# A change to a kernel

A Trainium2 kernel in Tile for eight cores. Each change is traced through the code before it is run; then its result is given, and at the end why.

## The inputs

From the reference program:

~~~python
kernel_name = 'mk_adj_preln_d2_adj_r2_287347'
_drawn_inputs = setup_float32
def setup_float32(seed: int=0):
    np.random.seed(seed)
    _w = jnp.asarray
    def _rec_inputs():
        import jax
        import jax.numpy as jnp
        _gk = jax.random.key(0)
        x = -0.0005207 + 1.001 * jax.random.normal(jax.random.fold_in(_gk, 1), (4096, 128), jnp.float32)
        _w = (1.0 + jnp.arange(4096, dtype=jnp.float32)) ** (-0.5)
        _w = _w / _w.mean()
        _pij = jnp.clip(0.000488281 * _w[:, None] * _w[None, :], 0.0, 1.0)
        _a = jax.random.uniform(jax.random.fold_in(_gk, 2), (4096, 4096)) < _pij
        _af = _a.astype(jnp.float32)
        adj = _af
        return (x, adj)
    x, adj = _rec_inputs()
    def _L0_gnn_setup():
        import jax, jax.numpy as jnp
        import numpy as np
        NEG_INF = -9000000000000000.0
        NEG_SLOPE = 0.2
        key = jax.random.key(0)
        k1, k2, k3, k4 = jax.random.split(key, 4)
        N, d_in, d_out = (4096, 128, 128)
        x = jax.random.normal(k1, (N, d_in), dtype=jnp.float32)
        adj = jax.random.randint(k2, (N, N), 0, 2).astype(jnp.float32)
        W = jax.random.normal(k3, (d_in, d_out), dtype=jnp.float32) * (1.0 / np.sqrt(d_in))
        a = jax.random.normal(k4, (2 * d_out,), dtype=jnp.float32) * (1.0 / np.sqrt(2 * d_out))
        return {'x': x, 'adj': adj, 'W': W, 'a': a}
    _L0_gnn_all = _L0_gnn_setup()
    _L0_gnn_in = {k: v for k, v in _L0_gnn_all.items() if k in ('W', 'a')}
    del _L0_gnn_all
    def _L1_gnn_setup():
        import jax, jax.numpy as jnp
        import numpy as np
        N = 4096
        D = 128
        CUTOFF = 1.0
        MU = 1.0
        SIGMA = 0.5
        def sensitivity(r, mu, sigma):
            return jnp.exp(-(1.0 / r - 1.0 / mu) ** 2 / (2.0 * sigma * sigma))
        key = jax.random.key(0)
        k_z, k_d, k_w = jax.random.split(key, 3)
        z = jax.random.normal(k_z, (N, D), dtype=jnp.float32)
        dist_matrix = jax.random.uniform(k_d, (N, N), dtype=jnp.float32) * 2.0 + 0.05
        W = jax.random.normal(k_w, (D, D), dtype=jnp.float32)
        B = jnp.zeros((D,), dtype=jnp.float32)
        return {'z': z, 'dist_matrix': dist_matrix, 'W': W, 'B': B}
    _L1_gnn_all = _L1_gnn_setup()
    _L1_gnn_in = {k: v for k, v in _L1_gnn_all.items() if k in ('W', 'B')}
    del _L1_gnn_all
    return {'x': x, 'adj': adj, 'L0_gnn_W': _L0_gnn_in['W'], 'L0_gnn_a': _L0_gnn_in['a'], 'L1_gnn_W': _L1_gnn_in['W'], 'L1_gnn_B': _L1_gnn_in['B']}
def setup_float32(seed=0):
    import zlib
    import numpy as np
    out = dict(_drawn_inputs(seed))
    spreads = {'L1_gnn_B': (0.0, 0.1)}
    factors = {}
    for name, (base, spread) in spreads.items():
        noise = np.random.default_rng([zlib.crc32(name.encode()), seed]).standard_normal(out[name].shape)
        drawn = base * np.exp(spread * noise) if base else spread * noise
        out[name] = jnp.asarray(drawn.astype(out[name].dtype))
    for name, factor in factors.items():
        out[name] = (out[name] * factor).astype(out[name].dtype)
    return out
def setup_inputs():
    return {k: jnp.asarray(v).astype(jnp.bfloat16) for k, v in setup_float32(0).items()}
~~~

## The kernel

This version passes the check below.

~~~python
import math
from concourse import bass, mybir
from concourse.libnrt import PhysicalAddress, get_dma_mask_from_physical, logical_to_physical_core_id
BF = mybir.dt.bfloat16
F32 = mybir.dt.float32
F16 = mybir.dt.float16
I16 = mybir.dt.int16
ALU = mybir.AluOpType
ACT = mybir.ActivationFunctionType
ENG = mybir.EngineType
RG = [list(range(8))]
CORES = ("core_a", "core_b", "hbm")
EPS = 1e-5
NEG10 = -14080
PAY = 130
WARM = 8
NEWT_CLAMP, NEWT_C, NEWT_S = -14976, 8.53125, 0.05505395
DERF = math.sqrt(math.pi) / 2
LN_EXP_SET = 6
def input_shard_spec():
    return {"x": (CORES, None), "adj": (CORES, None)}
def after(tc, ins, dep):
    tc.add_manual_dep(
        ins.ins, dep.ins.name,
        mybir.DependencyInfo(mybir.DependencyClass.Sync, mybir.DependencyReason.DATA), reason="dma order",
    )
def kernel(tc, ins, outs):
    nc = tc.nc
    x, adj, W0, a0, W1, B1 = (ins[k] for k in ("x", "adj", "L0_gnn_W", "L0_gnn_a", "L1_gnn_W", "L1_gnn_B"))
    out = outs[0]
    pid = nc.sync.partition_id()
    with (
        tc.sbuf_pool(name="const", bufs=1) as cp,
        tc.sbuf_pool(name="big", bufs=1) as bp,
        tc.sbuf_pool(name="work", bufs=2) as wp,
        tc.psum_pool(name="rtr", bufs=2) as rtp,
        tc.psum_pool(name="mtr", bufs=2) as mtp,
        tc.psum_pool(name="acc", bufs=1) as accp,
        tc.psum_pool(name="small", bufs=1) as smp,
        tc.manual_schedule(engines={ENG.DVE, ENG.Activation, ENG.PE, ENG.SP}),
    ):
        x_sb = cp.tile([128, 4, 128], BF, name="x_sb")
        nc.sync.dma_start(out=x_sb[:], in_=x[:, :].rearrange("(p b) d -> p b d", b=4))
        w0_sb = cp.tile([128, 128], BF, name="w0_sb")
        nc.scalar.dma_start(out=w0_sb[:], in_=W0[:, :])
        a_bc = cp.tile([128, 256], BF, name="a_bc")
        nc.sync.dma_start(out=a_bc[:], in_=a0[:].unsqueeze(0).to_broadcast([128, 256]))
        nc.scalar.add_instruction(
            mybir.InstLoadActFuncSet(
                name=nc.get_next_instruction_name(), act_func_set_id=LN_EXP_SET, engine=ENG.Activation, ins=[], outs=[]
            )
        )
        adj_sb = bp.tile([128, 8, 4, 512], BF, name="adj_sb")
        adj_v = adj[:, :].rearrange("(p b) (c j) -> c p b j", b=4, c=8)
        for c in range(3):
            nc.sync.dma_start(out=adj_sb[:, c], in_=adj_v[c])
        ident = cp.tile([128, 128], BF, name="ident")
        nc.gpsimd.memset(ident[:], 0.0)
        nc.gpsimd.affine_select(
            out=ident[:], in_=ident[:], compare_op=ALU.not_equal, fill=1.0, base=0,
            pattern=[[-1, 128]], channel_multiplier=1,
        )
        mhalf = cp.tile([128, 4], F32, name="mhalf")
        nc.vector.memset(mhalf[:], -0.5)
        ones = cp.tile([128, 128], BF, name="ones")
        nc.vector.memset(ones[:], 1.0)
        m_sb = bp.tile([128, 8, 4, 512], BF, name="m_sb")
        yT = bp.tile([128, 32, 512], F16, name="yT")
        wT = yT[:].bitcast(BF)
        def tiles(src, c, h, pool):
            pt = pool.tile([128, 2, 4, 128], BF, name="tr")
            for u in range(2):
                for ib in range(4):
                    blk = src[:, c, ib].rearrange("p (q e) -> p e q", e=4)[:, 2 * h + u]
                    nc.tensor.transpose(pt[:, u, ib], blk, ident[:])
            return pt[:].rearrange("p u b i -> p (u b i)")
        def mask(c):
            nc.vector.tensor_scalar(out=m_sb[:, c], in0=adj_sb[:, c], scalar1=0.0, scalar2=None, op0=ALU.is_gt)
        def ln(c, halves=(0, 1)):
            for h in halves:
                jt = 4 * c + 2 * h
                nc.scalar.activation(
                    out=yT[:, jt:jt + 2].rearrange("p u i -> p (u i)"),
                    in_=tiles(adj_sb, c, h, rtp), func=ACT.Ln, bias=1e-18,
                )
        def clip(c):
            ysl = yT[:, 4 * c:4 * c + 4]
            nc.vector.tensor_scalar(
                out=ysl.bitcast(I16), in0=ysl.bitcast(I16), scalar1=NEG10, scalar2=None, op0=ALU.min
            )
        def exp(c):
            ysl = yT[:, 4 * c:4 * c + 4]
            nc.scalar.activation(out=ysl, in_=ysl, func=ACT.Exp, scale=-1.0)
        def derf(c):
            nc.scalar.activation(
                out=wT[:, 4 * c:4 * c + 4], in_=yT[:, 4 * c:4 * c + 4],
                func=ACT.Derivative_Erf, scale=math.sqrt(2.0), bias=-math.sqrt(2.0),
            )
        ident16 = cp.tile([128, 128], F16, name="ident16")
        nc.gpsimd.tensor_copy(ident16[:], ident[:])
        nu, ne = {}, {}
        def newt_a(c):
            nu[c] = cp.tile([128, 4, 512], BF, name=f"nu{c}")
            ne[c] = cp.tile([128, 4, 512], F16, name=f"ne{c}")
            nc.vector.tensor_scalar(
                out=nu[c][:].bitcast(I16), in0=adj_sb[:, c].bitcast(I16), scalar1=-1.0, scalar2=float(NEWT_CLAMP),
                op0=ALU.mult, op1=ALU.min,
            )
            for h in range(2):
                hs = slice(2 * h, 2 * h + 2)
                nc.gpsimd.tensor_tensor(out=ne[c][:, hs], in0=adj_sb[:, c, hs], in1=nu[c][:, hs], op=ALU.mult)
        def newt_b(c):
            for h in range(2):
                e = ne[c][:, 2 * h:2 * h + 2]
                nc.gpsimd.tensor_scalar(out=e, in0=e, scalar1=1.0, scalar2=NEWT_C, op0=ALU.mult, op1=ALU.add)
                nc.gpsimd.tensor_tensor(out=e, in0=e, in1=nu[c][:, 2 * h:2 * h + 2], op=ALU.mult)
                nc.gpsimd.tensor_scalar(out=e, in0=e, scalar1=NEWT_S, scalar2=1.0, op0=ALU.mult, op1=ALU.add)
        def newt_c(c):
            v = ne[c][:].bitcast(I16)
            nc.vector.tensor_scalar(out=v, in0=v, scalar1=NEG10, scalar2=None, op0=ALU.min)
        def newt_t(c, pool):
            pts = []
            for h in range(2):
                pt = pool.tile([128, 2, 4, 128], F16, name="tr")
                for u in range(2):
                    for ib in range(4):
                        blk = ne[c][:, ib].rearrange("p (q e) -> p e q", e=4)[:, 2 * h + u]
                        nc.tensor.transpose(pt[:, u, ib], blk, ident16[:])
                pts.append(pt[:].rearrange("p u b i -> p (u b i)"))
            return pts
        def newt_w(c, pts):
            for h in range(2):
                jt = 4 * c + 2 * h
                nc.scalar.activation(
                    out=wT[:, jt:jt + 2].rearrange("p u i -> p (u i)"), in_=pts[h],
                    func=ACT.Derivative_Erf, scale=math.sqrt(2.0),
                )
        st0 = cp.tile([128, 4, 6], F32, name="st0")
        mv0 = cp.tile([128, 4, 2], F32, name="mv0")
        rs0 = cp.tile([128, 4], F32, name="rs0")
        for b in range(4):
            nc.vector.bn_stats(st0[:, b], x_sb[:, b])
        for b in range(4):
            nc.vector.bn_aggr(mv0[:, b], st0[:, b])
        nc.scalar.activation(out=rs0[:], in_=mv0[:, :, 1], func=ACT.Ln, bias=EPS)
        nc.scalar.activation(out=rs0[:], in_=rs0[:], func=ACT.Exp, scale=-0.5)
        wa = cp.tile([128, 2], F32, name="wa")
        junk = cp.tile([128, 2, 128], F32, name="junk")
        for k in range(2):
            nc.vector.scalar_tensor_tensor(
                out=junk[:, k], in0=w0_sb[:], scalar=1.0, in1=a_bc[:, k * 128:(k + 1) * 128],
                op0=ALU.mult, op1=ALU.mult, accum_out=wa[:, k:k + 1],
            )
        hn0 = cp.tile([128, 4, 128], BF, name="hn0")
        for b in range(4):
            nc.vector.tensor_scalar(
                out=hn0[:, b], in0=x_sb[:, b], scalar1=mv0[:, b, 0:1], scalar2=rs0[:, b:b + 1],
                op0=ALU.subtract, op1=ALU.mult,
            )
        pt0 = mtp.tile([128, 4, 128], BF, name="tr")
        for b in range(4):
            nc.tensor.transpose(pt0[:, b], hn0[:, b], ident[:])
        wab = cp.tile([128, 2], BF, name="wab")
        nc.vector.tensor_copy(wab[:], wa[:])
        wsrc = cp.tile([128, 128], BF, name="wsrc")
        nc.vector.tensor_scalar(out=wsrc[:], in0=ones[:], scalar1=wa[:, 0:1], scalar2=None, op0=ALU.mult)
        hT = cp.tile([128, 4, 128], BF, name="hT")
        nc.vector.tensor_scalar(out=hT[:], in0=pt0[:], scalar1=0.0, scalar2=None, op0=ALU.max)
        sd = mtp.tile([128, 4, 2], F32, name="tr")
        for b in range(4):
            nc.tensor.matmul(sd[:, b], lhsT=hT[:, b], rhs=wab[:], start=(b == 0), stop=(b == 3))
        wh = smp.tile([128, 4, 128], F32, name="wh")
        for b in range(4):
            nc.tensor.matmul(wh[:, b], lhsT=hT[:, b], rhs=w0_sb[:], start=(b == 0), stop=(b == 3))
        s_ps = smp.tile([128, 512], F32, name="s_ps")
        nc.tensor.matmul(s_ps[:], lhsT=wsrc[:], rhs=hT[:].rearrange("p b i -> p (b i)"), start=True, stop=True)
        F_own = cp.tile([128, 4], F32, name="F_own")
        Q_own = cp.tile([128, 4], F32, name="Q_own")
        d_own = cp.tile([128, 4], F32, name="d_own")
        D_bc = cp.tile([128, 512], BF, name="D_bc")
        mine = cp.tile([128, 4, PAY], BF, name="mine")
        nc.scalar.activation(out=F_own[:], in_=sd[:, :, 1], func=ACT.Exp, scale=0.2)
        nc.scalar.activation(out=mine[:, :, 128], in_=sd[:, :, 1], func=ACT.Exp, scale=0.2)
        nc.scalar.activation(out=mine[:, :, 129], in_=sd[:, :, 1], func=ACT.Exp, scale=0.8)
        mask(0)
        sent = nc.vector.tensor_tensor(
            out=mine[:, :, 0:128], in0=wh[:], in1=F_own[:].unsqueeze(2).to_broadcast([128, 4, 128]), op=ALU.mult
        )
        every = cp.tile([128, 8, 4, PAY], BF, name="every")
        ev_f = every[:].rearrange("p r b f -> p r (b f)")
        with tc.collective(replica_groups=RG, shared_outs=[ev_f], sems=1) as cc:
            inc = cc.remote_dma_broadcast_einops(
                ev_f, mine[:].rearrange("p b f -> p (b f)"), remote_sem=cc.sems[0], repeat="R p f -> S p R f"
            )
            cc.wait_inc(cc.sems[0], inc, acquire=[ev_f])
        w1_sb = cp.tile([128, 128], BF, name="w1_sb")
        after(tc, nc.sync.dma_start(out=w1_sb[:], in_=W1[:, :]), sent)
        nc.sync.dma_start(out=adj_sb[:, 3], in_=adj_v[3])
        dgl = cp.tile([128, 4], BF, name="dgl")
        with nc.allow_non_contiguous_dma(reason="diagonal"):
            nc.sync.dma_start(
                out=dgl[:].unsqueeze(2),
                in_=bass.AP(tensor=adj.tensor if hasattr(adj, "tensor") else adj, offset=pid * 512,
                            ap=[[4 * 4096 + 4, 128], [4097, 4], [1, 1]]),
            )
        for c in range(4, 8):
            nc.sync.dma_start(out=adj_sb[:, c], in_=adj_v[c])
        b_bc = cp.tile([128, 128], BF, name="b_bc")
        nc.sync.dma_start(out=b_bc[:], in_=B1[:].unsqueeze(0).to_broadcast([128, 128]))
        h2 = cp.tile([128, 4, PAY], BF, name="h2")
        nc.gpsimd.memset(h2[:, :, 128:130], 1.0)
        nc.scalar.activation(out=Q_own[:], in_=sd[:, :, 1], func=ACT.Exp, scale=0.8)
        nc.scalar.activation(out=d_own[:], in_=sd[:, :, 0], func=ACT.Exp, scale=-0.8)
        nc.scalar.activation(out=D_bc[:], in_=s_ps[:], func=ACT.Exp, scale=-0.8)
        gq = cp.tile([128, 4], F32, name="gq")
        cd = cp.tile([128, 4], F32, name="cd")
        cdiag = cp.tile([128, 4, 128], BF, name="cdiag")
        acc = [accp.tile([128, 2, 129], F32, name=f"acc{g}") for g in range(2)]
        gts, mts = {}, {}
        def mtr(t):
            mts[t] = [tiles(m_sb, t, h, mtp) for h in range(2)]
        def vec(t, between=None):
            gts[t] = wp.tile([128, 4, 512], BF, name="gt")
            for u in range(4):
                nc.vector.tensor_scalar(
                    out=gts[t][:, u], in0=D_bc[:], scalar1=every[:, t, u, 129:130], scalar2=None, op0=ALU.max
                )
            if between is not None:
                between()
            for h in range(2):
                g2 = gts[t][:, 2 * h:2 * h + 2].rearrange("p u i -> p (u i)")
                nc.vector.tensor_tensor(out=g2, in0=g2, in1=mts[t][h], op=ALU.mult)
        def amm(t, blocks=range(4)):
            for u in range(4):
                for b in blocks:
                    nc.tensor.matmul(
                        acc[b // 2][:, b % 2], lhsT=gts[t][:, u, b * 128:(b + 1) * 128], rhs=every[:, t, u, 0:129],
                        start=(t == 0 and u == 0 and b % 2 == 0), stop=(t == 7 and u == 3 and b % 2 == 1),
                    )
        ln(0)
        mask(1)
        newt_a(1)
        mask(2)
        ln(2)
        mtr(0)
        nc.vector.tensor_tensor(out=gq[:], in0=Q_own[:], in1=d_own[:], op=ALU.max)
        clip(0)
        exp(0)
        vec(0)
        mtr(1)
        amm(0)
        clip(2)
        exp(2)
        newt_b(1)
        mask(3)
        newt_a(3)
        nc.vector.scalar_tensor_tensor(out=cd[:], in0=dgl[:], scalar=0.0, in1=gq[:], op0=ALU.is_le, op1=ALU.mult)
        newt_b(3)
        for b in range(4):
            nc.gpsimd.tensor_scalar(out=cdiag[:, b], in0=ident[:], scalar1=cd[:, b:b + 1], scalar2=None, op0=ALU.mult)
        ln(4)
        vec(1)
        mtr(2)
        amm(1)
        mask(4)
        ln(5)
        vec(2, lambda: clip(4))
        exp(4)
        mtr(3)
        amm(2)
        mask(5)
        ln(6)
        vec(3, lambda: clip(5))
        exp(5)
        mtr(4)
        amm(3)
        ln(7)
        mask(6)
        vec(4, lambda: clip(6))
        exp(6)
        mtr(5)
        amm(4)
        mask(7)
        vec(5, lambda: clip(7))
        exp(7)
        mtr(6)
        amm(5)
        vec(6)
        mtr(7)
        amm(6)
        for b in range(4):
            nc.tensor.matmul(acc[b // 2][:, b % 2], lhsT=cdiag[:, b], rhs=mine[:, b, 0:129], start=False, stop=False)
        vec(7)
        newt_c(1)
        for g in range(2):
            amm(7, (2 * g, 2 * g + 1))
        npt = {1: newt_t(1, rtp)}
        for c in (0, 2, 4, 5, 6, 7):
            derf(c)
        newt_w(1, npt[1])
        warm = smp.tile([128, 512], F32, name="s_ps")
        for k in range(WARM):
            nc.tensor.matmul(
                warm[:], lhsT=ident[:], rhs=D_bc[:], start=(k == 0), stop=(k == WARM - 1)
            )
        x1 = cp.tile([128, 4, 128], F32, name="x1")
        rinv = cp.tile([128, 4], F32, name="rinv")
        r1 = cp.tile([128, 4, 128], BF, name="r1")
        st1 = cp.tile([128, 4, 6], F32, name="st1")
        mv1 = cp.tile([128, 4, 2], F32, name="mv1")
        ve1 = cp.tile([128, 4], F32, name="ve1")
        rs1 = cp.tile([128, 4], F32, name="rs1")
        h2s = [cp.tile([128, 8, 2, PAY], BF, name=f"h2s{g}") for g in range(2)]
        h2f = [t[:].rearrange("p r b f -> p r (b f)") for t in h2s]
        GS = [slice(0, 2), slice(2, 4)]
        with tc.collective(replica_groups=RG, shared_outs=h2f, sems=2) as cc:
            for g in range(2):
                nc.vector.reciprocal(rinv[:, GS[g]], acc[g][:, :, 128])
                for b in (2 * g, 2 * g + 1):
                    nc.vector.scalar_tensor_tensor(
                        out=x1[:, b], in0=acc[g][:, b % 2, 0:128], scalar=rinv[:, b:b + 1], in1=x_sb[:, b],
                        op0=ALU.mult, op1=ALU.add,
                    )
                for b in (2 * g, 2 * g + 1):
                    nc.vector.bn_stats(st1[:, b], x1[:, b])
                for b in (2 * g, 2 * g + 1):
                    nc.vector.bn_aggr(mv1[:, b], st1[:, b])
                nc.vector.tensor_scalar(out=ve1[:, GS[g]], in0=mv1[:, GS[g], 1], scalar1=EPS, scalar2=None, op0=ALU.add)
                nc.gpsimd.tensor_tensor(out=rs1[:, GS[g]], in0=ve1[:, GS[g]], in1=mhalf[:, GS[g]], op=ALU.pow)
            incs = []
            for g in range(2):
                for b in (2 * g, 2 * g + 1):
                    nc.vector.tensor_scalar(
                        out=r1[:, b], in0=x1[:, b], scalar1=mv1[:, b, 0:1], scalar2=rs1[:, b:b + 1],
                        op0=ALU.subtract, op1=ALU.mult,
                    )
                nc.vector.tensor_scalar(out=h2[:, GS[g], 0:128], in0=r1[:, GS[g]], scalar1=0.0, scalar2=None, op0=ALU.max)
                incs.append(cc.remote_dma_broadcast_einops(
                    h2f[g], h2[:, GS[g]].rearrange("p b f -> p (b f)"), remote_sem=cc.sems[g], repeat="R p f -> S p R f"
                ))
            for g in range(2):
                cc.wait_inc(cc.sems[g], incs[g], acquire=[h2f[g]])
        newt_c(3)
        npt[3] = newt_t(3, mtp)
        newt_w(3, npt[3])
        bsc = cp.tile([128, 128], F32, name="bsc")
        nc.vector.tensor_scalar(out=bsc[:], in0=b_bc[:], scalar1=DERF, scalar2=None, op0=ALU.mult)
        acc2 = [accp.tile([128, 2, 129], F32, name=f"acc{g}") for g in range(2)]
        def l1mm(gi, gj, chunks):
            for c in chunks:
                for q in range(2):
                    for b in (2 * gi, 2 * gi + 1):
                        nc.tensor.matmul(
                            acc2[gi][:, b % 2], lhsT=wT[:, 4 * c + 2 * gj + q, b * 128:(b + 1) * 128],
                            rhs=h2s[gj][:, c, q, 0:129],
                            start=c == 0 and gj == 0 and q == 0 and b % 2 == 0,
                            stop=c == 3 and gj == 1 and q == 1 and b % 2 == 1,
                        )
        for gj in range(2):
            for gi in range(2):
                l1mm(gi, gj, (0, 2, 4, 5))
        for gj in range(2):
            for gi in range(2):
                l1mm(gi, gj, (6, 7))
        for gi in range(2):
            for gj in range(2):
                l1mm(gi, gj, (1, 3))
        zn = cp.tile([128, 4, 128], BF, name="zn")
        zT = cp.tile([128, 4, 128], BF, name="zT")
        xr = cp.tile([128, 4, 128], F32, name="xr")
        x2 = cp.tile([128, 4, 128], BF, name="x2")
        res = [m_sb[:, g, :, :].rearrange("p b j -> p (b j)").rearrange("p (r f) -> p r f", r=8) for g in range(2)]
        out_v = out[:, :].rearrange("(r p g b) d -> g p r (b d)", r=8, g=2, b=2)
        for g in range(2):
            nc.scalar.activation(out=zn[:, GS[g]], in_=acc2[g][:, :, 0:128], func=ACT.Copy, scale=DERF)
            for q in range(2):
                nc.vector.scalar_tensor_tensor(
                    out=xr[:, 2 * g + q], in0=bsc[:], scalar=acc2[g][:, q, 128:129], in1=x1[:, 2 * g + q],
                    op0=ALU.mult, op1=ALU.add,
                )
            pt = mtp.tile([128, 2, 128], BF, name="tr")
            for q in range(2):
                nc.tensor.transpose(pt[:, q], zn[:, 2 * g + q], ident[:])
            nc.vector.tensor_copy(zT[:, GS[g]], pt[:])
            o = smp.tile([128, 2, 128], F32, name=("s_ps", "wh")[g])
            for q in range(2):
                nc.tensor.matmul(o[:, q], lhsT=zT[:, 2 * g + q], rhs=w1_sb[:], start=(q == 0), stop=(q == 1))
            nc.vector.tensor_tensor(out=x2[:, GS[g]], in0=o[:], in1=xr[:, GS[g]], op=ALU.add)
        with tc.collective(replica_groups=RG, shared_outs=res, sems=2) as cc:
            for arm in tc.SwitchCoreId([ENG.Pool]):
                rank = arm.logical % 8
                root = logical_to_physical_core_id(arm.logical - rank, arm.node_id_4)
                to = PhysicalAddress.from_phys(root)
                if rank:
                    for g in range(2):
                        cc.remote_dma(
                            res[g][:, rank], x2[:, GS[g]].rearrange("p b f -> p (b f)"), remote_sem=cc.sems[g],
                            pid=to.pnc, routing_id=to.rid,
                            dma_engine_mask=get_dma_mask_from_physical(int(arm) % 128, root),
                        )
                else:
                    cc.wait_entry_barrier(synchronizes=[])
                    inc = 0
                    for r in range(1, 8):
                        frm = logical_to_physical_core_id(arm.logical + r, arm.node_id_4)
                        inc += bin(get_dma_mask_from_physical(frm, root)).count("1")
                    for g in range(2):
                        cc.wait_inc(cc.sems[g], inc, acquire=[res[g][:, 1:8]])
        for g in range(2):
            nc.sync.dma_start(out=out_v[g, :, 0], in_=x2[:, GS[g]].rearrange("p b f -> p (b f)"))
            nc.sync.dma_start(out=out_v[g, :, 1:8], in_=res[g][:, 1:8])
~~~

## The check

Each version is built for the chip and then run in the instruction-level simulator with its race detector on. The run must end, and the outputs must be finite and agree with the reference within bounds. A version can fail by a data race, a semaphore race, a deadlock, NaN or inf, wrong values, a read of memory that it has not written, or a refusal by the build. The simulator fills memory that was never written with NaN and refuses most reads of bytes that still belong to an earlier tile. Tile gives a tile its slot at its first write; tiles of one tag take their slots in the order in which the code first writes them, while other ready work may be reordered; a deadlock over slots is found when the kernel is built.

## Change 1, to the kernel above

~~~diff
--- before.py
+++ after.py
@@ -13,7 +13,8 @@
 EPS = 1e-5
 NEG10 = -14080
 PAY = 130
-WARM = 8
+BOUND = 30.0
+WARM = 14
 NEWT_CLAMP, NEWT_C, NEWT_S = -14976, 8.53125, 0.05505395
 DERF = math.sqrt(math.pi) / 2
 LN_EXP_SET = 6
@@ -33,10 +34,8 @@
         tc.sbuf_pool(name="const", bufs=1) as cp,
         tc.sbuf_pool(name="big", bufs=1) as bp,
         tc.sbuf_pool(name="work", bufs=2) as wp,
-        tc.psum_pool(name="rtr", bufs=2) as rtp,
-        tc.psum_pool(name="mtr", bufs=2) as mtp,
+        tc.psum_pool(name="tr", bufs=1) as trp,
         tc.psum_pool(name="acc", bufs=1) as accp,
-        tc.psum_pool(name="small", bufs=1) as smp,
         tc.manual_schedule(engines={ENG.DVE, ENG.Activation, ENG.PE, ENG.SP}),
     ):
         x_sb = cp.tile([128, 4, 128], BF, name="x_sb")
@@ -64,25 +63,23 @@
         nc.vector.memset(mhalf[:], -0.5)
         ones = cp.tile([128, 128], BF, name="ones")
         nc.vector.memset(ones[:], 1.0)
-        m_sb = bp.tile([128, 8, 4, 512], BF, name="m_sb")
         yT = bp.tile([128, 32, 512], F16, name="yT")
         wT = yT[:].bitcast(BF)
-        def tiles(src, c, h, pool):
-            pt = pool.tile([128, 2, 4, 128], BF, name="tr")
-            for u in range(2):
-                for ib in range(4):
-                    blk = src[:, c, ib].rearrange("p (q e) -> p e q", e=4)[:, 2 * h + u]
-                    nc.tensor.transpose(pt[:, u, ib], blk, ident[:])
-            return pt[:].rearrange("p u b i -> p (u b i)")
-        def mask(c):
-            nc.vector.tensor_scalar(out=m_sb[:, c], in0=adj_sb[:, c], scalar1=0.0, scalar2=None, op0=ALU.is_gt)
-        def ln(c, halves=(0, 1)):
+        tn = ("trA", "trC", "trB")
+        rt = {}
+        def tiles(c, halves=(0, 1)):
+            if c not in rt:
+                rt[c] = trp.tile([128, 4, 4, 128], BF, name=tn[c % 3])
             for h in halves:
-                jt = 4 * c + 2 * h
-                nc.scalar.activation(
-                    out=yT[:, jt:jt + 2].rearrange("p u i -> p (u i)"),
-                    in_=tiles(adj_sb, c, h, rtp), func=ACT.Ln, bias=1e-18,
-                )
+                for u in (2 * h, 2 * h + 1):
+                    for ib in range(4):
+                        blk = adj_sb[:, c, ib].rearrange("p (q e) -> p e q", e=4)[:, u]
+                        nc.tensor.transpose(rt[c][:, u, ib], blk, ident[:])
+        def ln(c, us=slice(0, 4)):
+            nc.scalar.activation(
+                out=yT[:, 4 * c + us.start:4 * c + us.stop].rearrange("p u i -> p (u i)"),
+                in_=rt[c][:, us].rearrange("p u b i -> p (u b i)"), func=ACT.Ln, bias=1e-18,
+            )
         def clip(c):
             ysl = yT[:, 4 * c:4 * c + 4]
             nc.vector.tensor_scalar(
@@ -118,23 +115,18 @@
         def newt_c(c):
             v = ne[c][:].bitcast(I16)
             nc.vector.tensor_scalar(out=v, in0=v, scalar1=NEG10, scalar2=None, op0=ALU.min)
-        def newt_t(c, pool):
-            pts = []
-            for h in range(2):
-                pt = pool.tile([128, 2, 4, 128], F16, name="tr")
-                for u in range(2):
-                    for ib in range(4):
-                        blk = ne[c][:, ib].rearrange("p (q e) -> p e q", e=4)[:, 2 * h + u]
-                        nc.tensor.transpose(pt[:, u, ib], blk, ident16[:])
-                pts.append(pt[:].rearrange("p u b i -> p (u b i)"))
-            return pts
-        def newt_w(c, pts):
-            for h in range(2):
-                jt = 4 * c + 2 * h
-                nc.scalar.activation(
-                    out=wT[:, jt:jt + 2].rearrange("p u i -> p (u i)"), in_=pts[h],
-                    func=ACT.Derivative_Erf, scale=math.sqrt(2.0),
-                )
+        def newt_t(c, tag):
+            pt = trp.tile([128, 4, 4, 128], F16, name=tag)
+            for u in range(4):
+                for ib in range(4):
+                    blk = ne[c][:, ib].rearrange("p (q e) -> p e q", e=4)[:, u]
+                    nc.tensor.transpose(pt[:, u, ib], blk, ident16[:])
+            return pt
+        def newt_w(c, pt):
+            nc.scalar.activation(
+                out=wT[:, 4 * c:4 * c + 4].rearrange("p u i -> p (u i)"), in_=pt[:].rearrange("p u b i -> p (u b i)"),
+                func=ACT.Derivative_Erf, scale=math.sqrt(2.0),
+            )
         st0 = cp.tile([128, 4, 6], F32, name="st0")
         mv0 = cp.tile([128, 4, 2], F32, name="mv0")
         rs0 = cp.tile([128, 4], F32, name="rs0")
@@ -151,48 +143,59 @@
                 out=junk[:, k], in0=w0_sb[:], scalar=1.0, in1=a_bc[:, k * 128:(k + 1) * 128],
                 op0=ALU.mult, op1=ALU.mult, accum_out=wa[:, k:k + 1],
             )
-        hn0 = cp.tile([128, 4, 128], BF, name="hn0")
-        for b in range(4):
-            nc.vector.tensor_scalar(
-                out=hn0[:, b], in0=x_sb[:, b], scalar1=mv0[:, b, 0:1], scalar2=rs0[:, b:b + 1],
-                op0=ALU.subtract, op1=ALU.mult,
-            )
-        pt0 = mtp.tile([128, 4, 128], BF, name="tr")
-        for b in range(4):
-            nc.tensor.transpose(pt0[:, b], hn0[:, b], ident[:])
         wab = cp.tile([128, 2], BF, name="wab")
         nc.vector.tensor_copy(wab[:], wa[:])
         wsrc = cp.tile([128, 128], BF, name="wsrc")
         nc.vector.tensor_scalar(out=wsrc[:], in0=ones[:], scalar1=wa[:, 0:1], scalar2=None, op0=ALU.mult)
+        hn0 = cp.tile([128, 4, 128], BF, name="hn0")
+        for b in range(4):
+            (nc.gpsimd if b == 3 else nc.vector).tensor_scalar(
+                out=hn0[:, b], in0=x_sb[:, b], scalar1=mv0[:, b, 0:1], scalar2=rs0[:, b:b + 1],
+                op0=ALU.subtract, op1=ALU.mult,
+            )
+        tiles(0, (0,))
+        ln(0, slice(0, 2))
+        pt0 = accp.tile([128, 4, 128], BF, name="acc0")
+        for b in range(4):
+            nc.tensor.transpose(pt0[:, b], hn0[:, b], ident[:])
         hT = cp.tile([128, 4, 128], BF, name="hT")
         nc.vector.tensor_scalar(out=hT[:], in0=pt0[:], scalar1=0.0, scalar2=None, op0=ALU.max)
-        sd = mtp.tile([128, 4, 2], F32, name="tr")
+        sd = accp.tile([128, 4, 2], F32, name="acc1")
         for b in range(4):
             nc.tensor.matmul(sd[:, b], lhsT=hT[:, b], rhs=wab[:], start=(b == 0), stop=(b == 3))
-        wh = smp.tile([128, 4, 128], F32, name="wh")
+        ws = trp.tile([128, 2, 512], F32, name="trB")
+        wh = ws[:, 0].rearrange("p (b f) -> p b f", b=4)
+        s_ps = ws[:, 1]
         for b in range(4):
             nc.tensor.matmul(wh[:, b], lhsT=hT[:, b], rhs=w0_sb[:], start=(b == 0), stop=(b == 3))
-        s_ps = smp.tile([128, 512], F32, name="s_ps")
-        nc.tensor.matmul(s_ps[:], lhsT=wsrc[:], rhs=hT[:].rearrange("p b i -> p (b i)"), start=True, stop=True)
+        nc.tensor.matmul(s_ps, lhsT=wsrc[:], rhs=hT[:].rearrange("p b i -> p (b i)"), start=True, stop=True)
+        tiles(0, (1,))
+        tiles(1)
         F_own = cp.tile([128, 4], F32, name="F_own")
-        Q_own = cp.tile([128, 4], F32, name="Q_own")
         d_own = cp.tile([128, 4], F32, name="d_own")
         D_bc = cp.tile([128, 512], BF, name="D_bc")
         mine = cp.tile([128, 4, PAY], BF, name="mine")
+        qd = cp.tile([128, 4, 2], F32, name="qd")
+        nc.scalar.activation(out=qd[:, :, 0], in_=sd[:, :, 1], func=ACT.Exp, scale=0.8, bias=-0.8 * BOUND)
+        nc.scalar.activation(out=qd[:, :, 1], in_=sd[:, :, 1], func=ACT.Copy)
         nc.scalar.activation(out=F_own[:], in_=sd[:, :, 1], func=ACT.Exp, scale=0.2)
         nc.scalar.activation(out=mine[:, :, 128], in_=sd[:, :, 1], func=ACT.Exp, scale=0.2)
-        nc.scalar.activation(out=mine[:, :, 129], in_=sd[:, :, 1], func=ACT.Exp, scale=0.8)
-        mask(0)
         sent = nc.vector.tensor_tensor(
-            out=mine[:, :, 0:128], in0=wh[:], in1=F_own[:].unsqueeze(2).to_broadcast([128, 4, 128]), op=ALU.mult
+            out=mine[:, :, 0:128], in0=wh, in1=F_own[:].unsqueeze(2).to_broadcast([128, 4, 128]), op=ALU.mult
         )
         every = cp.tile([128, 8, 4, PAY], BF, name="every")
+        eqd = cp.tile([128, 8, 4, 2], F32, name="eqd")
         ev_f = every[:].rearrange("p r b f -> p r (b f)")
-        with tc.collective(replica_groups=RG, shared_outs=[ev_f], sems=1) as cc:
-            inc = cc.remote_dma_broadcast_einops(
-                ev_f, mine[:].rearrange("p b f -> p (b f)"), remote_sem=cc.sems[0], repeat="R p f -> S p R f"
-            )
-            cc.wait_inc(cc.sems[0], inc, acquire=[ev_f])
+        eqd_f = eqd[:].rearrange("p r b f -> p r (b f)")
+        with tc.collective(replica_groups=RG, shared_outs=[eqd_f, ev_f], sems=2) as cc:
+            inc0 = cc.remote_dma_broadcast_einops(
+                eqd_f, qd[:].rearrange("p b f -> p (b f)"), remote_sem=cc.sems[0], repeat="R p f -> S p R f"
+            )
+            inc1 = cc.remote_dma_broadcast_einops(
+                ev_f, mine[:].rearrange("p b f -> p (b f)"), remote_sem=cc.sems[1], repeat="R p f -> S p R f"
+            )
+            cc.wait_inc(cc.sems[0], inc0, acquire=[eqd_f])
+            cc.wait_inc(cc.sems[1], inc1, acquire=[ev_f])
         w1_sb = cp.tile([128, 128], BF, name="w1_sb")
         after(tc, nc.sync.dma_start(out=w1_sb[:], in_=W1[:, :]), sent)
         nc.sync.dma_start(out=adj_sb[:, 3], in_=adj_v[3])
@@ -209,27 +212,23 @@
         nc.sync.dma_start(out=b_bc[:], in_=B1[:].unsqueeze(0).to_broadcast([128, 128]))
         h2 = cp.tile([128, 4, PAY], BF, name="h2")
         nc.gpsimd.memset(h2[:, :, 128:130], 1.0)
-        nc.scalar.activation(out=Q_own[:], in_=sd[:, :, 1], func=ACT.Exp, scale=0.8)
-        nc.scalar.activation(out=d_own[:], in_=sd[:, :, 0], func=ACT.Exp, scale=-0.8)
-        nc.scalar.activation(out=D_bc[:], in_=s_ps[:], func=ACT.Exp, scale=-0.8)
+        nc.scalar.activation(out=D_bc[:], in_=s_ps, func=ACT.Exp, scale=-0.8, bias=-0.8 * BOUND)
+        nc.scalar.activation(out=d_own[:], in_=sd[:, :, 0], func=ACT.Exp, scale=-0.8, bias=-0.8 * BOUND)
         gq = cp.tile([128, 4], F32, name="gq")
         cd = cp.tile([128, 4], F32, name="cd")
         cdiag = cp.tile([128, 4, 128], BF, name="cdiag")
         acc = [accp.tile([128, 2, 129], F32, name=f"acc{g}") for g in range(2)]
-        gts, mts = {}, {}
-        def mtr(t):
-            mts[t] = [tiles(m_sb, t, h, mtp) for h in range(2)]
-        def vec(t, between=None):
+        gts = {}
+        def vec(t):
             gts[t] = wp.tile([128, 4, 512], BF, name="gt")
             for u in range(4):
                 nc.vector.tensor_scalar(
-                    out=gts[t][:, u], in0=D_bc[:], scalar1=every[:, t, u, 129:130], scalar2=None, op0=ALU.max
+                    out=gts[t][:, u], in0=D_bc[:], scalar1=eqd[:, t, u, 0:1], scalar2=None, op0=ALU.max
                 )
-            if between is not None:
-                between()
-            for h in range(2):
-                g2 = gts[t][:, 2 * h:2 * h + 2].rearrange("p u i -> p (u i)")
-                nc.vector.tensor_tensor(out=g2, in0=g2, in1=mts[t][h], op=ALU.mult)
+            g2 = gts[t][:].rearrange("p u i -> p (u i)")
+            nc.vector.tensor_tensor(
+                out=g2, in0=g2, in1=rt[t][:].rearrange("p u b i -> p (u b i)").bitcast(I16), op=ALU.min
+            )
         def amm(t, blocks=range(4)):
             for u in range(4):
                 for b in blocks:
@@ -237,68 +236,63 @@
                         acc[b // 2][:, b % 2], lhsT=gts[t][:, u, b * 128:(b + 1) * 128], rhs=every[:, t, u, 0:129],
                         start=(t == 0 and u == 0 and b % 2 == 0), stop=(t == 7 and u == 3 and b % 2 == 1),
                     )
-        ln(0)
-        mask(1)
+        ln(0, slice(2, 4))
         newt_a(1)
-        mask(2)
+        clip(0)
+        tiles(2)
         ln(2)
-        mtr(0)
-        nc.vector.tensor_tensor(out=gq[:], in0=Q_own[:], in1=d_own[:], op=ALU.max)
-        clip(0)
+        nc.vector.tensor_tensor(out=gq[:], in0=qd[:, :, 0], in1=d_own[:], op=ALU.max)
         exp(0)
         vec(0)
-        mtr(1)
+        tiles(3)
         amm(0)
+        newt_b(1)
         clip(2)
         exp(2)
-        newt_b(1)
-        mask(3)
+        vec(1)
+        tiles(4)
+        ln(4)
+        amm(1)
         newt_a(3)
         nc.vector.scalar_tensor_tensor(out=cd[:], in0=dgl[:], scalar=0.0, in1=gq[:], op0=ALU.is_le, op1=ALU.mult)
         newt_b(3)
         for b in range(4):
             nc.gpsimd.tensor_scalar(out=cdiag[:, b], in0=ident[:], scalar1=cd[:, b:b + 1], scalar2=None, op0=ALU.mult)
-        ln(4)
-        vec(1)
-        mtr(2)
-        amm(1)
-        mask(4)
+        vec(2)
+        tiles(5)
         ln(5)
-        vec(2, lambda: clip(4))
+        amm(2)
+        clip(4)
         exp(4)
-        mtr(3)
-        amm(2)
-        mask(5)
+        vec(3)
+        tiles(6)
         ln(6)
-        vec(3, lambda: clip(5))
+        amm(3)
+        vec(4)
+        clip(5)
         exp(5)
-        mtr(4)
-        amm(3)
+        tiles(7)
         ln(7)
-        mask(6)
-        vec(4, lambda: clip(6))
+        amm(4)
+        vec(5)
+        clip(6)
         exp(6)
-        mtr(5)
-        amm(4)
-        mask(7)
-        vec(5, lambda: clip(7))
-        exp(7)
-        mtr(6)
         amm(5)
         vec(6)
-        mtr(7)
+        for b in range(4):
+            nc.tensor.matmul(acc[b // 2][:, b % 2], lhsT=cdiag[:, b], rhs=mine[:, b, 0:129], start=False, stop=False)
         amm(6)
-        for b in range(4):
-            nc.tensor.matmul(acc[b // 2][:, b % 2], lhsT=cdiag[:, b], rhs=mine[:, b, 0:129], start=False, stop=False)
         vec(7)
+        clip(7)
+        exp(7)
         newt_c(1)
         for g in range(2):
             amm(7, (2 * g, 2 * g + 1))
-        npt = {1: newt_t(1, rtp)}
+        npt = {1: newt_t(1, "trA")}
         for c in (0, 2, 4, 5, 6, 7):
             derf(c)
         newt_w(1, npt[1])
-        warm = smp.tile([128, 512], F32, name="s_ps")
+        warm = trp.tile([128, 512], F32, name="trB")
         for k in range(WARM):
             nc.tensor.matmul(
                 warm[:], lhsT=ident[:], rhs=D_bc[:], start=(k == 0), stop=(k == WARM - 1)
@@ -341,7 +335,7 @@
             for g in range(2):
                 cc.wait_inc(cc.sems[g], incs[g], acquire=[h2f[g]])
         newt_c(3)
-        npt[3] = newt_t(3, mtp)
+        npt[3] = newt_t(3, "trC")
         newt_w(3, npt[3])
         bsc = cp.tile([128, 128], F32, name="bsc")
         nc.vector.tensor_scalar(out=bsc[:], in0=b_bc[:], scalar1=DERF, scalar2=None, op0=ALU.mult)
@@ -369,20 +363,20 @@
         zT = cp.tile([128, 4, 128], BF, name="zT")
         xr = cp.tile([128, 4, 128], F32, name="xr")
         x2 = cp.tile([128, 4, 128], BF, name="x2")
-        res = [m_sb[:, g, :, :].rearrange("p b j -> p (b j)").rearrange("p (r f) -> p r f", r=8) for g in range(2)]
+        res = [adj_sb[:, g, :, :].rearrange("p b j -> p (b j)").rearrange("p (r f) -> p r f", r=8) for g in range(2)]
         out_v = out[:, :].rearrange("(r p g b) d -> g p r (b d)", r=8, g=2, b=2)
+        ptz = trp.tile([128, 2, 8, 128], BF, name="trC")
         for g in range(2):
-            nc.scalar.activation(out=zn[:, GS[g]], in_=acc2[g][:, :, 0:128], func=ACT.Copy, scale=DERF)
             for q in range(2):
                 nc.vector.scalar_tensor_tensor(
                     out=xr[:, 2 * g + q], in0=bsc[:], scalar=acc2[g][:, q, 128:129], in1=x1[:, 2 * g + q],
                     op0=ALU.mult, op1=ALU.add,
                 )
-            pt = mtp.tile([128, 2, 128], BF, name="tr")
+            nc.scalar.activation(out=zn[:, GS[g]], in_=acc2[g][:, :, 0:128], func=ACT.Copy, scale=DERF)
             for q in range(2):
-                nc.tensor.transpose(pt[:, q], zn[:, 2 * g + q], ident[:])
-            nc.vector.tensor_copy(zT[:, GS[g]], pt[:])
-            o = smp.tile([128, 2, 128], F32, name=("s_ps", "wh")[g])
+                nc.tensor.transpose(ptz[:, g, q], zn[:, 2 * g + q], ident[:])
+            nc.vector.tensor_copy(zT[:, GS[g]], ptz[:, g, 0:2])
+            o = trp.tile([128, 2, 128], F32, name=("trB", "trA")[g])
             for q in range(2):
                 nc.tensor.matmul(o[:, q], lhsT=zT[:, 2 * g + q], rhs=w1_sb[:], start=(q == 0), stop=(q == 1))
             nc.vector.tensor_tensor(out=x2[:, GS[g]], in0=o[:], in1=xr[:, GS[g]], op=ALU.add)
~~~

### Trace

**1. Hunks in order.**
- Constants: `BOUND = 30.0` is new and `WARM` goes from 8 to 14.
- Pools: `rtr`, `mtr` and `small` become `trp` (bufs=1, tags trA/trB/trC). `acc0`/`acc1` stay.
- `m_sb` and `mask` go. `tiles` fills a four-u tile per chunk, and `ln` takes a u slice.
- `newt_t`/`newt_w` use one tile.
- Prologue: block 3 of `hn0` moves to gpsimd, `pt0` takes tag acc0, `sd` takes acc1, and `wh`/`s_ps` are halves of `ws` (trB).
- Send: new `qd`/`eqd` and two semaphores. The writes of `Q_own` and `mine[:, :, 129]` go.
- `vec` masks with `ALU.min` against PSUM bits read as I16. The main sequence is reordered.
- Tail: `res` lies in `adj_sb`, `ptz` takes trC, and `o` takes trB then trA.

**2. PSUM space.** A `[128, 4, 4, 128]` BF tile is 2048 × 2 = 4096 bytes, two banks. Three tags make six banks. `acc0` and `acc1` are at most 2 × 129 × 4 = 1032 bytes, one bank each. The total is eight banks, exactly the memory. A transpose writes 256 bytes, and u = 0,1 fill exactly the first 2048 bytes, so no PE output crosses a bank. `ws` puts `wh` in one bank and `s_ps` in the other, so their `start` flags do not clear each other's bits.

**3. Can the single slots deadlock?**
- `tn[c % 3]` gives trA: chunks 0, 3, 6; trC: 1, 4, 7; trB: `ws`, 2, 5.
- First trip: `tiles(2)` needs `ws` free. Its readers are `sent` (DVE, before `newt_a(1)`) and `D_bc` (ACT, before `ln(0, slice(2, 4))`). That activation needs `tiles(0, (1,))`, which PE issues before `tiles(2)`.
- `tiles(3)` needs `vec(0)`, which needs `D_bc`, `eqd` and chunk 0 but no later PE work. `amm(0)` follows.
- Middle: `tiles(5)` needs `ln(2)` and `vec(2)`. `vec(2)` needs the `gt` slot of `vec(0)`, freed by `amm(0)`, already ahead on PE. ACT then runs `ln(5)` before `exp(4)`; `clip(4)` needs only `ln(4)`.
- `tiles(6)` needs `vec(3)`; chunk 3 has no `ln`. `vec(3)` needs `amm(1)`, earlier.
- Last: `tiles(7)` needs `vec(4)` and `ln(4)`. `vec(7)` needs `amm(5)`. `newt_t(1, "trA")` follows the readers of chunk 6, and `newt_t(3, "trC")` those of chunk 7.

No cycle appears.

**4. acc tags.** `pt0` is read by `hT`. `sd` is read by `qd`, `F_own`, `mine[:, :, 128]` and `d_own`. None of these waits on `amm(0)`, so both slots free. The first `start` in each acc bank is at b % 2 == 0; the odd block then finds clear bits and overwrites. `cdiag` moves between `amm(5)` and `amm(6)`, inside the open group.

**5. Does `min` against I16 mask correctly?** The bf16 pattern of 1.0 is 0x3F80, or 16256 as an integer; 0.0 is 0. `g` is positive, so min yields 0 off an edge and `g` on one while g < 16256. `qd` holds exp(0.8·d − 24) and `D_bc` exp(−0.8·s − 24), reaching 16256 only near d = 42 or s = −42, far beyond scores of normalised inputs. The common factor e⁻²⁴ is also in `d_own` and `gq`, so it cancels in numerator and column 128. About 3.8e-11 is comfortable in bf16.

The instruction has one PSUM input, as the Trainium skill's PSUM page requires for VectorE, and reads 2-byte elements at aligned addresses. No page states a refusal of mixed I16 and BF inputs.

**6. Who writes what the two sends read?** For `qd`, slot 0 is written by the Exp with `bias=-0.8 * BOUND` and slot 1 by `func=ACT.Copy`, so all of `[128, 4, 2]` is written. For `mine`, shape `[128, 4, PAY]` with `PAY = 130`:
- columns 0 to 127: `sent`;
- column 128: `out=mine[:, :, 128]`, Exp with scale 0.2;
- column 129: its only writer was `out=mine[:, :, 129]`, which the diff deletes.

Does some memset cover column 129? `nc.gpsimd.memset(h2[:, :, 128:130], 1.0)` names `h2`. Nothing else names `mine` before the broadcast. `mine` is a bufs=1 tile under its own name, so no earlier contents serve.

**7. Does the send skip that column?** The source is `mine[:].rearrange("p b f -> p (b f)")`: 4 × 130 = 520 elements per partition, offsets 129, 259, 389 and 519 included. Those four bf16 values on all 128 partitions of every core were never written, and the simulator holds NaN there. The second broadcast therefore reads unwritten memory on every schedule.

**8. Does it reach an output?** `amm` reads `every[:, t, u, 0:129]` and the diagonal matmul reads `mine[:, b, 0:129]`. `vec` now reads `eqd[:, t, u, 0:1]`. Column 129 of `every` has no reader, so the NaN stops there. The fault is the read by the DMA itself, not a wrong number.

**9. Remaining semaphores and waits.** `cc.sems[0]` and `cc.sems[1]` each serve one transfer, and each wait acquires its own buffer, so neither count can be filled by the other transfer.

**10. Tail.** `res` is `adj_sb[:, 0]` and `adj_sb[:, 1]`, 8 × 256 elements each. Their readers are the transposes and `newt_a(1)`, long before; root readiness passes through the collective on `shared_outs=res`, whose internals are not printed. `ptz[:, g]` starts a fresh bank per g, so PE writing g = 1 does not meet DVE reading g = 0. `warm` (trB) has no reader, and `o` follows it; `o` for g = 1 follows `newt_w(1)` in trA.

**11. Weighing.** Slots, masking and scaling hold. The one certain fault is column 129 of `mine`, read by the broadcast after its only writer was removed. The remaining doubt is whether the check objects to a DMA copying unwritten padding nobody consumes; it names a read of unwritten memory as a failure. The forecast is that the run stops at that broadcast.

Verdict before the run: it reads memory that it has not written, or goes out of bounds (chance of passing: 22 in 100).

### Result

The version read memory that it had not written, or went out of bounds.

~~~text
concourse.bass_interp.WorkerFailure: Worker process crashed during simulation: 7 (exit code 1), 8 (exit code 1)
Worker 7 raised RuntimeError: Attempt to read data for sbuf tensor mine_218 (id: 27) accessed memory that's partially uninitialized
(The other workers' errors are in this exception's `raised`, and on stderr.)
~~~

## Why change 1 failed

Another version passed the same check. Against the failing version:

~~~diff
--- before.py
+++ after.py
@@ -175,6 +175,7 @@
         d_own = cp.tile([128, 4], F32, name="d_own")
         D_bc = cp.tile([128, 512], BF, name="D_bc")
         mine = cp.tile([128, 4, PAY], BF, name="mine")
+        nc.gpsimd.memset(mine[:, :, 129:130], 0.0)
         qd = cp.tile([128, 4, 2], F32, name="qd")
         nc.scalar.activation(out=qd[:, :, 0], in_=sd[:, :, 1], func=ACT.Exp, scale=0.8, bias=-0.8 * BOUND)
         nc.scalar.activation(out=qd[:, :, 1], in_=sd[:, :, 1], func=ACT.Copy)
~~~

The change deletes `nc.scalar.activation(out=mine[:, :, 129], in_=sd[:, :, 1], func=ACT.Exp, scale=0.8)`, the only writer of column 129 of `mine`, because the score factor now travels in `qd`. The payload width stays `PAY = 130`, and the broadcast still sends `mine[:].rearrange("p b f -> p (b f)")`: 4 × 130 = 520 elements per partition. Columns 0 to 127 come from `sent` and column 128 from the remaining Exp, so the four elements at offsets 129, 259, 389 and 519 have no writer before the send.

The message names `mine_218` and says "partially uninitialized", which fits 516 of 520 elements written. The instruction is not named; by the code it is the broadcast, since the only other read of `mine`, the diagonal matmul, takes `mine[:, b, 0:129]`, all of it written.

The repair's `nc.gpsimd.memset(mine[:, :, 129:130], 0.0)` writes exactly those elements, so every byte sent is defined. The rule, that a read of unwritten memory fails, comes from the check and the message.

On a chip only padding would carry stale bits: `amm` reads `every[:, t, u, 0:129]` and `vec` reads `eqd`, so by the code no result uses the column. Only the checker objects; a chip run is not run.

The trace in hindsight. The forecast was right. Steps 6 and 7 decided it: the listing of writers for columns 0 to 127, 128 and 129, then the count of 520 elements sent. Step 8 correctly stops the unwritten values at column 129 of `every`.

Step 10 says openly that the collective's internals are not printed, and step 5 leaves the mixed I16 and BF inputs open. The pass of the other version settles, for the simulator, the doubts on slots, the `min` mask, the `BOUND` scaling and `res` in `adj_sb`. The result also settles step 11's doubt about unread padding.

To carry over. When a change moves a value out of a packed payload into another buffer, list the writer of every column that the whole-tile send still reads, and either shrink the payload or fill the vacated column.
